# A change to a kernel

A Trainium2 kernel in raw Bass. Each change is traced through the code before it is run; then its result is given, and at the end why.

## The inputs

From the reference program:

~~~python
kernel_name = 'mk_decoder_postln_d4_seqx_r8_7cb74f'
~~~

The reference program's inputs, by name, type and shape:

~~~text
x: float32 [4, 256, 128]
ctx_768: float32 [4, 1601, 96]
mask_BxS2_bf1: bool [4, 1601]
L0_attn_WQ: float32 [128, 128]
L0_attn_WK: float32 [128, 128]
L0_attn_WV: float32 [128, 128]
L0_xattn_Wq: float32 [128, 128]
L0_xattn_Wk: float32 [96, 128]
L0_xattn_Wv: float32 [96, 128]
L0_xattn_Wo: float32 [128, 128]
L0_ffn_Ws1: float32 [128, 64]
L0_ffn_Ws2: float32 [64, 128]
L0_ffn_W1: float32 [8, 128, 64]
L0_ffn_W2: float32 [8, 64, 128]
L0_ffn_Wr: float32 [128, 8]
L1_attn_Wq: float32 [128, 128]
L1_attn_Wk: float32 [128, 128]
L1_attn_Wv: float32 [128, 128]
L1_attn_g_scale: float32 []
L1_xattn_Wq: float32 [128, 128]
L1_xattn_bq: float32 [128]
L1_xattn_Wk: float32 [96, 128]
L1_xattn_bk: float32 [128]
L1_xattn_Wv: float32 [96, 128]
L1_xattn_bv: float32 [128]
L1_ffn_router_prob: float32 [4, 256, 4]
L1_ffn_norm_w: float32 [128]
L1_ffn_norm_b: float32 [128]
L1_ffn_q_w: float32 [128, 128]
L1_ffn_q_b: float32 [128]
L1_ffn_k_w: float32 [128, 128]
L1_ffn_k_b: float32 [128]
L1_ffn_v_w: float32 [128, 128]
L1_ffn_v_b: float32 [128]
L1_ffn_o_w: float32 [128, 128]
L1_ffn_o_b: float32 [128]
L2_attn_Wq: float32 [128, 128]
L2_attn_Wk: float32 [128, 128]
L2_attn_Wv: float32 [128, 128]
L2_attn_Wo: float32 [128, 128]
L2_attn_bo: float32 [128]
L2_attn_gamma: float32 [128]
L2_attn_beta: float32 [128]
L2_xattn_Wq: float32 [128, 128]
L2_xattn_bq: float32 [128]
L2_xattn_Wk: float32 [96, 128]
L2_xattn_bk: float32 [128]
L2_xattn_Wv: float32 [96, 128]
L2_xattn_bv: float32 [128]
L2_xattn_W1: float32 [128, 256]
L2_xattn_b1: float32 [256]
L2_xattn_W2: float32 [256, 128]
L2_xattn_b2: float32 [128]
L2_ffn_gate_w: float32 [8, 128]
L2_ffn_gate_b: float32 [8]
L2_ffn_up_w: float32 [8, 408, 128]
L2_ffn_up_b: float32 [8, 408]
L2_ffn_gp_w: float32 [8, 408, 128]
L2_ffn_gp_b: float32 [8, 408]
L2_ffn_down_w: float32 [8, 128, 408]
L2_ffn_down_b: float32 [8, 128]
L3_attn_in_proj_w: float32 [4, 384, 128]
L3_attn_in_proj_b: float32 [4, 384]
L3_attn_out_proj_w: float32 [4, 128, 128]
L3_attn_out_proj_b: float32 [4, 128]
L3_attn_ffn1_w: float32 [4, 512, 128]
L3_attn_ffn1_b: float32 [4, 512]
L3_attn_ffn2_w: float32 [4, 128, 512]
L3_attn_ffn2_b: float32 [4, 128]
L3_attn_ln1_w: float32 [4, 128]
L3_attn_ln1_b: float32 [4, 128]
L3_attn_ln2_w: float32 [4, 128]
L3_attn_ln2_b: float32 [4, 128]
L3_attn_final_w: float32 [128]
L3_attn_final_b: float32 [128]
L3_xattn_Wq: float32 [128, 1024]
L3_xattn_Wk: float32 [96, 1024]
L3_xattn_Wv: float32 [96, 1024]
L3_xattn_Wo: float32 [1024, 128]
L3_xattn_bo: float32 [128]
L3_ffn_weight_q: int8 [128, 128]
L3_ffn_weight_scale: float32 [128]
L3_ffn_bias: float32 [128]
~~~

## The kernel

This version passes the check below. Parts that the changes do not touch are left out, as marked.

~~~python
from contextlib import ExitStack
import numpy as np
import concourse.bass as bass
from concourse import mybir
F32 = mybir.dt.float32
F32R = mybir.dt.float32r
BF16 = mybir.dt.bfloat16
I8 = mybir.dt.int8
U8 = mybir.dt.uint8
I32 = mybir.dt.int32
ALU = mybir.AluOpType
ACT = mybir.ActivationFunctionType
AX = mybir.AxisListType
NB, T, D = 4, 256, 128
NKEY, CD = 1601, 96
CR = CD + 2
NKT = 13
# ... lines 18 to 22 left out
CH = [0, 400, 800, 1199]
CHN = 402
# ... lines 25 to 27 left out
FE, FT, NE = 408, 102, 8
# ... lines 29 to 46 left out
    add(q=128, k=128, v=128, band=512)
    add(q=512, k=128, v=128, o=128, qv=4, lo=2, tail=1, ts=1024, kb=1, tm=128, seln=128, seld=128)
    add(s1=64, w1=512, s2=128, w2=512, r=8, idx=16)
    add(wq=128, wk=128, v=128, g=1, ts=1024, tq=1024, kc=256, seln=128, seld=128)
    add(q=128, k=128, v=128, qb=1)
    add(q=512, k=512, v=128, o=128, qv=4, kv=4, lo=2, nw=1, nb=1, mt=256, mr=256, vb=128, ob=128, seln=128, seld=128)
    add(q=128, k=128, v=128, o=128, bo=128, ga=128, be=128)
    add(q=512, k=128, v=128, qv=4, lo=2, tail=1, ts=1024, kb=1, w1=256, b1=2, w2=256, b2=128, seln=128, seld=128)
    for _ in range(2):
        add(gp=NE // 2 * FE, up=NE // 2 * FE, dn=NE // 2 * 4 * 128, gb=16, ub=16, gw=8, gwb=8, idx=16)
    for L in CAUSAL:
        own = dict(ts=1024, tq=1024, kc=256, qc=256, sl=4, cma=128, cm2=128, lo=1) if L == L3A else {}
        own.update(dict(fw=128, fb=128, qt=1024, kt=8 * CD) if L == 13 else {})
        add(q=128, k=128, v=128, o=128, qb=1, kb=1, f1=512, f2=512, f1b=4, l1w=1, l1b=1, l2w=1, l2b=1, vb=128, ob=128, f2b=128,
            seln=128, seld=128, **own)
    add(bo=128, ta=16 * CD, v=1024, o=2048, tail=1)
    add(ws=128, bi=128)
# ... lines 64 to 98 left out
class Dry:
    def matmul(self, *a, **k):
        return self
    def transpose(self, *a, **k):
        return self
    def activation(self, *a, **k):
        return self
# ... lines 106 to 113 left out
    def scalar_tensor_tensor(self, *a, **k):
        return self
    def tensor_reduce(self, *a, **k):
        return self
    def tensor_tensor_reduce(self, *a, **k):
        return self
    def reciprocal(self, *a, **k):
        return self
# ... lines 122 to 131 left out
    def then_inc(self, *a):
        return self
class Signals:
    def __init__(self, order):
        self.order, self.sems, self.value, self.total = order, {}, {}, {}
# ... lines 137 to 145 left out
    def sig(self, kind, *key):
        book, by = self.book, 16 if self.name == "sync" else 1
        self.made += 1
        self.latest = (kind, *key)
        if by == 16:
            kind = "_".join([kind, *map(str, dma_place(kind, *key))])
        kind = SHARED.get(kind, kind)
        if book.counting:
            owner, total = book.total.get(kind, (self.name, 0))
            assert owner == self.name and self.latest not in book.value, self.latest
            book.total[kind] = (owner, total + by)
            lane = kind if by == 16 else self.name
            book.value[self.latest] = (kind, total + by, lane, self.made, self.at)
            return None, by
        return book.sems[kind], by
    def tick(self):
        return self.sig(self.name + "_step", self.made)
    def wait_ge(self, kind, *key):
        book = self.book
        if book.counting:
            return
        name, value, lane, place, at = book.value[(kind, *key)]
        assert at <= self.at, (kind, key, book.order[self.at])
        if self.known.get(lane, 0) < place:
            self.known[lane] = place
            self.eng.wait_ge(book.sems[name], value)
class Plan:
    def __init__(self):
        self.order, self.chains, self.turn = [], {b: [] for b in range(NB)}, 0
        self.slot, self.ripe, self.age = 0, dict.fromkeys(range(NB), 0), {b: b for b in range(NB)}
    def go(self, n, *a):
        self.order.append((n, a))
# ... lines 178 to 185 left out
    def append(self, b, steps, rest):
        if not self.chains[b]:
            self.ripe[b], self.age[b] = self.slot + rest, self.slot
        self.chains[b] += steps
# ... lines 190 to 194 left out
    def deal(self, hidden):
        self.slot += 1
        by_age = sorted(self.chains, key=self.age.get)
        for b in by_age:
            while self.chains[b] and self.chains[b][0][0] in OFF_TENSOR and self.slot >= self.ripe[b]:
                self.take(b)
        for b in by_age:
            if self.chains[b] and self.slot >= self.ripe[b] and (hidden or self.chains[b][0][0] != "f1"):
                n = self.take(b)
                if n == "f1":
                    self.take(b)
                if n == "f2" and self.chains[b] and self.chains[b][0][0] == "st":
                    self.take(b)
                return
    def flush(self, b):
        self.order += self.chains[b]
        self.chains[b] = []
    def drain(self, beside=()):
        beside = list(beside)
        while any(self.chains.values()):
            self.pop()
            self.order += beside[:1]
            beside = beside[1:]
        self.order += beside
OFF_TENSOR = ("st", "ln", "aff13", "top", "second2", "eg2", "prob2", "norm3", "root3")
# ... lines 220 to 223 left out
def chain(L, b):
    ln = [("ln", (L, b, 0))]
    xt = [("xt", (L, b))]
    if L == 0:
        return xt + [("qk0", (b,)), ("v0", (b,)), ("s0", (b,)), ("t0", (b,)), ("av0", (b,))] + ln
# ... lines 229 to 247 stand in the diff
        return xt + vv + [("rows3", (b,)), ("norm3", (b,)), ("root3", (b,)), ("turn3", (b,))]
    return [("st", (L, b)), ("ln", (L, b, 0))] + xt + vv
def behind_heads(L, b):
    if L == 3:
        return [("ov", (L, b)), ("on3", (b,)), ("ln", (L, b, 0))]
    if L == 5:
        return [("ov", (L, b)), ("out5", (b,)), ("ln", (L, b, 1))]
    if L == 1:
        return [("ov", (L, b)), ("out1", (b,)), ("ln", (L, b, 0))]
    if L == 7:
        return [("ov", (L, b)), ("w17", (b,)), ("out7", (b,)), ("ln", (L, b, 0))]
    c = [("ov", (L, b)), ("out10", (L, b)), ("ln", (L, b, 1)), ("xt2", (L, b)), ("f1", (L, b, 0)), ("f1", (L, b, 1)),
         ("f2", (L, b))]
    if L == 13:
        c += [("ln", (L, b, 2)), ("aff13", (b,)), ("ln", (L, b, 3))]
# ... lines 263 to 267 left out
def cross_layer(p, L):
# ... lines 269 to 278 left out
    def queries(i):
        if i < 16:
            p.go("qp", *units[i])
# ... lines 282 to 304 left out
    for after in (2, 3, 4, 5) if L == 1 else (8,):
# ... lines 306 to 315 left out
    for i, (_, b, g) in enumerate(units):
# ... lines 317 to 335 left out
        queries(i + 2)
# ... lines 337 to 340 left out
        if g == 1:
            if b + 1 < NB:
                p.go("xt", L, b + 1)
            mask(b + 1)
            keys(b + 1, 0, 2)
        if g == 3 and b + 2 < NB:
            p.go("ctx", L, b + 2)
    weigh(16, -3)
    weigh(16, -2)
def wide_heads(p):
    L = 5
# ... lines 352 to 357 stand in the diff
            p.go("ms", *units[i], 0)
            p.go("ms", *units[i], 1)
# ... lines 360 to 368 stand in the diff
    most(0)
    p.go("ml", *units[0])
    for i in range(17):
        project(i + 2)
# ... lines 373 to 389 left out
def narrow_heads(p, layers):
# ... lines 391 to 394 left out
        L, b, _ = units[i]
# ... lines 396 to 423 left out
    for i in range(n + 1):
# ... lines 425 to 428 left out
        p.deal(True)
        if i:
            L, b, g = units[i - 1]
            p.go("aw", L, b, g)
# ... lines 433 to 438 stand in the diff
                    later.append((L + 1, b))
        most(i + 1, 0)
        p.deal(False)
        scores(i, 1)
        most(i + 1, 1)
        p.deal(False)
        scores(i, 0)
def last_cross(p):
    L = L3X
# ... lines 448 to 451 left out
    def ready(i):
        b, q = units[i]
        if q == 0:
            p.flush(b)
            p.go("xt", L, b)
# ... lines 457 to 521 left out
    p.chains[3] += chain(L3F, 3)
    p.drain()
def make_order():
# ... lines 525 to 528 left out
    p.go("ctx", 1, 0)
    p.go("ones", 1)
    for b in range(NB):
        p.chains[b] += chain(0, b)
    for _ in range(8):
        p.pop()
    p.drain(cross_ahead(1))
    p.go("ones_self", 3)
# ... lines 537 to 551 stand in the diff
    p.go("ones", 7)
    for b in range(NB):
        p.chains[b] += chain(6, b)
    for _ in range(4):
        p.pop()
    p.drain(cross_ahead(7))
    cross_layer(p, 7)
    p.drain()
    weights(p, 9)
    def finished(b):
        for c in range(b):
            if p.chains[c]:
                p.take(c)
        p.go("ln", 9, b, 0)
        p.append(b, before_heads(L3A, b), 0)
    p.go("ones_h")
    for b in range(NB):
        p.chains[b] += [("xt", (8, b)), ("gate", (b,)), ("top", (8, b)), ("second8", (b,)), ("comb", (b,))]
    p.drain()
    for e in range(NE):
        for b in range(NB):
# ... lines 573 to 580 left out
            if (e, b) == (NE - 3, 3):
                p.go("ones_self", L3A)
# ... lines 583 to 587 left out
    p.flush(0)
# ... lines 589 to 592 left out
    return p.order
CU = [(L, b, g) for L in CROSS for b in range(NB) for g in range(4)]
SU = [(5, b, g) for b in range(NB) for g in range(4)]
NU = [(L, b, g) for L in NARROW for b in range(NB) for g in range(4)]
XU = [(b, q) for b in range(NB) for q in range(8)]
# ... lines 598 to 613 stand in the diff
         "sc15": "p15"}
BANKS.update({n: ("E", 1) for n in ("kp", "sp", "qp", "mr", "vx")})
def banks(n, a):
    if n in ("xt", "ov") and a[0] in CROSS or n in ("out1", "w17", "out7"):
        return "E", 1
    if n == "mc" and a[0] != 3 and a[3] == 0:
        return "M", 1
    return BANKS[n]
def freed(n, a, i=None):
    if n == "av15":
        return ("o_part15", *a[:-1])
    if n == "aw":
        return ("o_self", *a)
    if n == "as":
        return ("o_self", a[0], a[1], a[2] + 1)
    if n == "av":
        return ("o_part", *a[:-1])
    if n == "t4":
# ... lines 632 to 637 stand in the diff
def decoder(nc, A, out):
    order = make_order()
    book = Signals(order)
    with ExitStack() as ctx:
        def sb(name, cols, dt=F32, rows=128):
            return ctx.enter_context(nc.sbuf_tensor(name, [rows, cols], dt))
        def ps(name, cols):
            return ctx.enter_context(nc.psum_tensor(name, [128, cols], F32))
        bank_tile = ps("banks", 7 * 512)
        a_tile = ps("heads", 512)
        wslot = [sb("wslot0", SLOT_COLS[0]), sb("wslot1", SLOT_COLS[1])]
        X = sb("X", NB * T)
        cst = sb("cst", 128 + 1)
        ident, neg_half = cst[:, 0:128], cst[:, 128:129]
        ones_row, ones_col = sb("ones_row", 128, rows=1), sb("ones_col", 1)
        identr, cmr = sb("identr", 128, F32R), sb("cmr", CHN, F32R)
        wqb, wqi, identb = sb("wqb", 128, BF16), sb("wqi", 32, I32), sb("identb", 128, BF16)
        xT_, z_, xb_, sm_ = [[sb(f"{n}{b}", c) for b in range(NB)] for n, c in (("xT", T), ("z", T), ("xb", T), ("sm", 192))]
# ... lines 656 to 659 left out
        P = sb("P", 4096)
# ... lines 661 to 675 left out
        O_ = [sb(f"O{i}", 1024) for i in range(2)]
        On_, rden_ = [sb(f"On{i}", T) for i in range(NB)], sb("rden", T)
        tmp = [sb(f"tmp{b}", 1792) for b in range(NB)]
        sel2 = tmp[0][0:8, 1536:1792].bitcast(BF16)
        tiles = {"S": ((3, 4), (5, 6)), "M": ((0,), (1,), (2,)), "S4": ((3,), (4,), (5,), (6,)),
                 "D": ((3, 4), (5, 6)), "E": ((3,), (4,), (5,), (6,)), "A": ((7,),)}
        tile_of, users_before, turn, user = {}, {}, dict.fromkeys(tiles, 0), {}
        def assign(n, a, pool, i, key):
            of = tiles[pool][turn[pool] % len(tiles[pool])]
            turn[pool] += 1
            tile_of[(n, *a, i)] = a_tile[:, :] if pool == "A" else bank_tile[:, 512 * of[0]:512 * of[-1] + 512]
            users_before[(n, *a, i)] = [done for k in of for done in user.get(k, ())]
            for k in of:
                user[k] = (key, ("slots_v", *a)) if n == "sl" else (key,)
        def place_banks():
            for n, a in order:
                if n not in BANKS:
                    continue
                pool, many = banks(n, a)
                if pool == "A":
                    if n == "aw" or a[-1] == 0 and not (n == "as" and a[2] % 2):
                        assign(n, a, pool, 0, freed(n, a))
# ... lines 698 to 706 stand in the diff
            o += COLUMN_OF[L]
            return wslot[SLOT_OF[L]][0:rows, o:o + n]
        def xrow(b):
            return X[:, b * T:(b + 1) * T]
        def v2(ap):
            return ap.rearrange("p (t d) -> p t d", t=2)
# ... lines 713 to 759 left out
        def tensor(T_):
            pe = T_.eng
            def bank(n, *a, i=0):
                for done in users_before[(n, *a, i)]:
                    T_.wait_ge(*done)
                return tile_of[(n, *a, i)]
# ... lines 766 to 775 left out
            for n, a in T_.steps():
# ... lines 777 to 780 left out
                elif n in ("xt", "xt2"):
# ... lines 782 to 784 left out
                    if normed:
                        T_.wait_ge("norm", L, b, 0 if n == "xt" else 1)
# ... lines 787 to 792 left out
                    pe.transpose(m[:, 128:256], v2(src)[:, 1, :], ident).then_inc(*T_.sig(n + "_mm", L, b))
# ... lines 794 to 806 left out
                elif n == "t0":
                    b, = a
                    T_.wait_ge("p0", b)
# ... lines 810 to 821 left out
                elif n == "kp":
                    L, b, j = a
                    T_.wait_ge("w", L)
                    T_.wait_ge("ctx", L, b)
# ... lines 826 to 828 left out
                elif n == "sp":
# ... lines 830 to 837 left out
                    pe.matmul(m[:, 0:CHN], turn_k[g][1], k_low[:, s0:s0 + CHN], start=False, stop=True).then_inc(
# ... lines 839 to 982 left out
                elif n == "sl":
                    L, b, g = a
                    hi, lo = split_qk(L, b)
# ... lines 986 to 995 left out
                    pe.matmul(mq, turn_q[g][1], lo[:, 0:256], start=False, stop=True).then_inc(*T_.sig("sl_mm", *a))
# ... lines 997 to 1086 left out
                elif n == "on3":
# ... lines 1088 to 1091 left out
                    pe.transpose(m[:, 128:256], On_[b][:, 128:256], ident).then_inc(*T_.sig("sum_mm", 3, b))
# ... lines 1093 to 1111 left out
                    rows_out(bank(n, L, b), [tmp[b][:, 256 * f:256 * f + 256] for f in range(4)],
                             [W(L, "f2")[:, 128 * f:128 * f + 128] for f in range(4)]).then_inc(*T_.sig("f2_mm", L, b))
                elif n == "q4":
                    x, m = source(4, a[0]), bank(n, *a)
# ... lines 1116 to 1121 stand in the diff
                        *T_.sig("k4_mm", *a))
                elif n == "v4":
                    b, j = a
                    m = bank(n, *a)
                    for k in range(4 * j, min(4 * j + 4, NKT)):
                        rows = min(128, NKEY - 128 * k)
                        last = pe.matmul(m[0:rows, 128 * (k % 4):128 * (k % 4) + 128], ctxs[b % 2][0:CR, 128 * k:128 * k + rows],
                                         W(4, "v", CR), start=True, stop=True)
                    last.then_inc(*T_.sig("v4_mm", *a))
                elif n == "s4":
# ... lines 1132 to 1140 stand in the diff
                    T_.wait_ge("exp4", b, i)
                    m = bank(n, *a)
# ... lines 1143 to 1149 stand in the diff
                    T_.wait_ge("p4_even", b, i, 2)
                    T_.wait_ge("p4_odd", b, i, 3)
                    T_.wait_ge("v4_copied", b, 3)
                    m = bank(n, *a)
                    pt = weights4(b)
                    for k in range(NKT):
                        rows = min(128, NKEY - 128 * k)
                        last = pe.matmul(m[:, 0:128], pt[0:rows, 128 * k:128 * k + 128], Vb[b % 2][0:rows, 128 * k:128 * k + 128],
                                         start=(k == 0), stop=(k == NKT - 1))
                    last.then_inc(*T_.sig("av4_mm", *a))
                elif n in ("q6", "v6"):
                    x = source(6, a[0])
                    rows_out(bank(n, *a), [x], [W(6, n[0])]).then_inc(*T_.sig(n + "_mm", *a))
                elif n == "k6":
                    m = bank(n, *a)
                    pe.matmul(m[:, 0:T], W(6, "k"), xT_[a[0]][:, :], start=True, stop=True).then_inc(*T_.sig("k6_mm", *a))
                elif n == "t6":
# ... lines 1167 to 1173 left out
                    pe.transpose(m[:, 384:512], tmp[b][:, 128:256], ident).then_inc(*T_.sig("t6_mm", b))
# ... lines 1175 to 1254 left out
                elif n == "v15":
                    b, q, j = a
                    T_.wait_ge("w", L3X)
                    T_.wait_ge("ctx", L3X, b)
# ... lines 1259 to 1305 left out
        def scalar(S):
            act = S.eng
            for n, a in S.steps():
# ... lines 1309 to 1351 left out
                elif n == "qp":
# ... lines 1353 to 1360 left out
                    act.activation(tqc, m[:, 0:T], ACT.Identity, bias=col).then_inc(*S.sig("q_rounded", *a))
                elif n == "sc":
# ... lines 1363 to 1368 left out
                    act.activation(p_cross(c, k, r)[:, 0:w], tile_of[(n, *a, 0)][:, 0:w], ACT.Exp, scale=C8).then_inc(
                        *S.sig("p", *a))
                elif n == "vx":
                    L, b, j = a
                    m, k0, w = tile_of[(n, *a, 0)], 4 * j, min(4, NKT - 4 * j)
                    S.wait_ge("vx_mm", *a)
# ... lines 1375 to 1383 left out
                elif n == "oc":
# ... lines 1385 to 1388 left out
                    act.copy(O_[b % 2][:, 256 * g:256 * g + 256], a_tile[:, 0:256]).then_inc(*S.sig("o_part", *a))
                elif n == "w17":
# ... lines 1391 to 1394 left out
                    act.activation(tmp[b][:, 256:512], m[:, 256:512], ACT.Relu, bias=W(7, "b1")[:, 1:2]).then_inc(
                        *S.sig("hidden7", b))
                elif n == "eg2":
                    b, = a
                    S.wait_ge("gap2", b)
                    act.activation(sm_[b][:, 162:164], sm_[b][:, 162:164], ACT.Exp).then_inc(*S.sig("exp_gap2", b))
# ... lines 1401 to 1408 left out
                elif n == "norm3":
                    S.wait_ge("norms3", *a)
                    act.activation(sm_[a[0]][:, 128:192], sm_[a[0]][:, 64:128], ACT.Sqrt).then_inc(*S.sig("roots3", *a))
# ... lines 1412 to 1423 left out
                elif n == "turn":
                    L, j = a
                    if L == L3A and j == 1:
                        S.wait_ge("slopes")
                        act.copy(P[:, 0:1024].bitcast(F32R), P[:, 1024:2048]).then_inc(*S.sig("consts"))
                elif n == "kq":
# ... lines 1430 to 1440 left out
                    else:
# ... lines 1442 to 1444 left out
                        act.activation(hi[:, 256:512], m[:, 256:512], ACT.Identity, bias=W(L, "kb")).then_inc(
# ... lines 1446 to 1457 left out
                elif n == "se":
# ... lines 1459 to 1463 left out
                    act.activation(p_narrow(u)[:, 2 * h:2 * h + 2, 0:w], tile_of[(n, *a, 0)].rearrange("p (i n) -> p i n", i=2)[:, :, 0:w],
                                   ACT.Exp, scale=1.0 if L == 3 else C8).then_inc(*S.sig("p_narrow", *a))
# ... lines 1466 to 1485 left out
                elif n == "ss":
# ... lines 1487 to 1491 left out
                    act.activation(p_self(s), tile_of[(n, *a, 0)], ACT.Exp, scale=float(128 ** -0.5)).then_inc(*S.sig("p_self", *a))
                elif n == "f1":
# ... lines 1494 to 1496 left out
                    for i in range(2):
                        f = 2 * j + i
                        last = act.activation(tmp[b][:, 256 * f:256 * f + 256], m[:, 256 * i:256 * i + 256], ACT.Gelu,
                                              bias=W(L, "f1b")[:, f:f + 1])
                    last.then_inc(*S.sig("hidden", *a))
                elif n == "q4":
# ... lines 1503 to 1505 left out
                    act.activation(O_[b % 2][:, 0:256], tile_of[(n, b, 0)][:, 0:T], ACT.Identity, bias=W(4, "qb")).then_inc(
                        *S.sig("q4_copied", b))
                elif n == "k4":
                    b, j = a
                    S.wait_ge("k4_mm", *a)
                    lo, hi = (1200 - CH[3], CHN) if j == 3 else (0, 400)
                    act.copy(tmp[b][:, CH[j] + lo:CH[j] + hi], tile_of[(n, *a, 0)][:, lo:hi]).then_inc(*S.sig("k4_copied", *a))
                elif n == "v4":
                    b, j = a
                    w, rows = min(4, NKT - 4 * j), 128 if j < 3 else NKEY - 128 * 12
                    S.wait_ge("v4_mm", *a)
                    if b >= 2:
                        S.wait_ge("av4_mm", b - 2, 1)
                    act.copy(Vb[b % 2][0:rows, 512 * j:512 * j + 128 * w], tile_of[(n, *a, 0)][0:rows, 0:128 * w]).then_inc(
                        *S.sig("v4_copied", *a))
# ... lines 1521 to 1535 stand in the diff
                    if j % 2 == 0:
                        w = 4
                        S.wait_ge("t4_mm", *a)
# ... lines 1539 to 1542 left out
                elif n == "q6":
                    b, = a
                    S.wait_ge("max_q6", b)
                    for i in range(2):
                        last = act.activation(tmp[b][:, 128 * i:128 * i + 128], tile_of[(n, b, 0)][:, 128 * i:128 * i + 128], ACT.Exp,
                                              bias=sm_[b][:, 26 + i:27 + i], accum_out=sm_[b][:, 28 + i:29 + i])
                    last.then_inc(*S.sig("exp_q6", b))
                elif n == "k6":
                    b, = a
                    S.wait_ge("max_k6", b)
                    act.activation(tmp[b][:, 256:512], tile_of[(n, b, 0)][:, 0:T], ACT.Exp, bias=sm_[b][:, 32:33],
                                   accum_out=sm_[b][:, 33:34]).then_inc(*S.sig("exp_k6", b))
# ... lines 1555 to 1560 left out
                elif n == "c6":
# ... lines 1562 to 1564 left out
                    act.activation(tmp[b][:, 1280:1408], tile_of[(n, b, 0)][:, 0:128], ACT.Identity, scale=sm_[b][:, 34:35]).then_inc(
# ... lines 1566 to 1569 left out
                elif n == "gate":
                    b, = a
                    S.wait_ge("max_gate", b)
                    for i in range(2):
                        last = act.activation(sm_[b][:, 146 + 8 * i:154 + 8 * i], tile_of[(n, b, 0)][:, 8 * i:8 * i + 8], ACT.Exp,
                                              bias=sm_[b][:, 162 + i:163 + i], accum_out=sm_[b][:, 164 + i:165 + i])
                    last.then_inc(*S.sig("exp_gate", b))
                elif n == "ex":
# ... lines 1578 to 1584 left out
                    act.activation(expert_tiles(e, b)[0][0:FT, f, :], tile_of[(n, *a, 0)][0:FT, 0:256], ACT.Identity,
                                   bias=W(L, "gb", FT)[:, c:c + 1]).then_inc(*S.sig("gate_part", *a))
# ... lines 1587 to 1601 left out
                elif n == "split":
                    b, j = a
                    S.wait_ge("ctx", L3X, b)
# ... lines 1605 to 1631 left out
                elif n == "sc15":
# ... lines 1633 to 1642 left out
                    act.activation(p_last(v, k), tile_of[(n, *a, 0)], ACT.Exp, scale=0.125).then_inc(*S.sig("p15", *a))
# ... lines 1644 to 1654 left out
        def vector(V):
            dve = V.eng
            def own():
                V.wait_ge(*V.latest)
# ... lines 1659 to 1671 left out
            def residual(n, L, b, base):
                V.wait_ge("sum_mm", L, b)
                dve.tensor_tensor(z_[b][:, :], tile_of[(n, b, 0)][:, 0:T], base, ALU.add).then_inc(*V.sig("sum_out", n, b))
                moments(z_[b][:, :], b, L, b, 0)
            for n, a in V.steps():
# ... lines 1677 to 1750 left out
                    dve.scalar_tensor_tensor(qq[:, :], hqc.bitcast(F32), W(L, "lo")[:, 0:1], tqc, ALU.mult, ALU.add).then_inc(
                        *V.sig("q_slots", *a))
# ... lines 1753 to 1765 left out
                elif n == "mr":
# ... lines 1767 to 1771 left out
                    dve.tensor_reduce(Mx[c % 2][:, :].rearrange("p (t c) -> p t c", t=2)[:, :, 0:128:32].rearrange("p t r -> p r t"),
                                      part[c % 2][:, 0:32].rearrange("p (r t c) -> p r t c", r=4, t=2), AX.X, ALU.max,
                                      negate=True).then_inc(*V.sig("row_max", *a))
# ... lines 1775 to 1836 left out
                elif n == "prob2":
                    b, = a
                    s = sm_[b]
                    dv, r1, r2, o1, o2 = s[:, 162:164], s[:, 164:166], s[:, 166:168], s[:, 30:46], s[:, 46:62]
# ... lines 1841 to 1866 left out
                elif n == "norm3":
                    b, = a
                    rows, sq, n2 = tmp[b][:, 0:512], tmp[b][:, 512:1024], sm_[b][:, 64:128]
# ... lines 1870 to 1876 left out
                elif n == "root3":
                    b, = a
                    rows, rs = tmp[b][:, 0:512], sm_[b][:, 128:192]
                    V.wait_ge("roots3", b)
                    dve.reciprocal(rs, rs).then_inc(*V.tick())
# ... lines 1882 to 1919 left out
                        dve.scalar_tensor_tensor(ks[3][:, T:5 * T], P[:, 0:1024], W(L, "lo"), P[:, 1024:2048], ALU.mult,
                                                 ALU.add).then_inc(*V.sig("turn", L))
                elif n == "kq":
                    L, b = a
                    hi, lo = split_qk(L, b)
                    V.wait_ge("kq_rounded", *a)
                    if L == 3:
                        dve.tensor_tensor(lo, tmp[b][:, 512:1024], hi.bitcast(F32), ALU.subtract).then_inc(*V.sig("kq_low", *a))
# ... lines 1928 to 1932 left out
                elif n == "mc":
# ... lines 1934 to 1940 left out
                    dve.tensor_reduce(Mx[u % 2][:, 128 * h:128 * h + 128:32], tile_of[(n, *a, 0)].rearrange("p (r n) -> p r n", n=w), AX.X,
                                      ALU.max, negate=True).then_inc(*V.sig("head_max", *a))
# ... lines 1943 to 1956 left out
                elif n == "pk":
# ... lines 1958 to 1964 left out
                    dve.scalar_tensor_tensor(kk[:, 0:T], h[:, 0:256], W(L, "lo")[:, 1:2], t[:, 0:256], ALU.mult, ALU.add).then_inc(
                        *V.sig("k_self", *a))
                    dve.scalar_tensor_tensor(t[:, 256:512], h[:, 256:512], W(L, "lo")[:, 0:1], t[:, 256:512], ALU.mult,
                                             ALU.add).then_inc(*V.tick())
# ... lines 1969 to 1973 left out
                elif n == "ms":
# ... lines 1975 to 1980 left out
                    dve.tensor_reduce(Mx5[s % 2].rearrange("p (t c) -> p t c", t=2)[:, :, 64 * r:64 * r + 1],
                                      tile_of[(n, *a, 0)].rearrange("p (t n) -> p t n", t=2), AX.X, ALU.max, negate=True).then_inc(
                        *V.sig("head_max", *a))
                elif n == "os":
# ... lines 1985 to 1994 left out
                    dve.tensor_copy(O_[b % 2][:, 256 * quad:256 * quad + 256], a_tile[:, 0:256]).then_inc(*V.sig("o_self", *a))
# ... lines 1996 to 2023 left out
                elif n == "aff13":
                    b, = a
                    z = z_[b][:, :]
# ... lines 2027 to 2031 left out
                    own()
                    dve.tensor_tensor(z, z, XO[:, b * T:b * T + T], ALU.add).then_inc(*V.tick())
                    moments(z, b, 13, b, 3)
# ... lines 2035 to 2048 stand in the diff
                        w, rows = min(4, NKT - 4 * j), 128 if j < 3 else NKEY - 128 * 12
                        V.wait_ge("t4_mm", *a)
                        if i or b >= 2:
                            V.wait_ge("av4_mm", b if i else b - 2, 1 - i)
                        dve.tensor_copy(weights4(b)[0:rows, 512 * j:512 * j + 128 * w],
                                        tile_of[(n, *a, 0)][0:rows, 0:128 * w]).then_inc(*V.sig("p4_odd", *a))
                elif n == "av4":
# ... lines 2056 to 2067 stand in the diff
                elif n == "q6":
                    b, = a
                    s, qr = sm_[b], tmp[b][:, 0:256]
                    V.wait_ge("q6_mm", b)
                    dve.tensor_reduce(s[:, 26:28], v2(tile_of[(n, b, 0)][:, 0:T]), AX.X, ALU.max, negate=True).then_inc(
                        *V.sig("max_q6", b))
                    V.wait_ge("exp_q6", b)
                    dve.reciprocal(s[:, 30:32], s[:, 28:30]).then_inc(*V.tick())
# ... lines 2076 to 2079 left out
                elif n == "k6":
                    b, = a
                    s = sm_[b]
                    V.wait_ge("k6_mm", b)
                    dve.tensor_reduce(s[:, 32:33], tile_of[(n, b, 0)][:, 0:T], AX.X, ALU.max, negate=True).then_inc(
                        *V.sig("max_k6", b))
                    V.wait_ge("exp_k6", b)
                    dve.reciprocal(s[:, 34:35], s[:, 33:34]).then_inc(*V.sig("k6_inverse", b))
# ... lines 2088 to 2100 left out
                elif n == "gate":
# ... lines 2102 to 2105 left out
                    dve.tensor_reduce(s[:, 162:164], tile_of[(n, b, 0)][:, 0:16].rearrange("p (t n) -> p t n", t=2), AX.X, ALU.max,
                                      negate=True).then_inc(*V.sig("max_gate", b))
                    V.wait_ge("exp_gate", b)
                    dve.reciprocal(s[:, 164:166], s[:, 164:166]).then_inc(*V.tick())
# ... lines 2110 to 2112 left out
                elif n == "comb":
# ... lines 2114 to 2121 left out
                    dve.reciprocal(ws, ws).then_inc(*V.tick())
# ... lines 2123 to 2163 left out
                elif n == "mx15":
                    b, q, j = a
                    v = XU.index((b, q))
                    for i in range(2):
                        at = 4 * (j // 2) + 2 * (j % 2) + i
                        V.wait_ge("mx15_mm", *a, i)
                        dve.tensor_reduce(part[v % 2][:, at:at + 1], tile_of[(n, *a, i)][:, 0:CHN], AX.X, ALU.max).then_inc(
                            *V.sig("chunk_max15", *a, i))
                elif n == "mr15":
# ... lines 2173 to 2176 left out
                    dve.tensor_reduce(row_cols(v)[:, CD:CD + 4], part[v % 2][:, 0:16].rearrange("p (a c) -> p a c", a=4), AX.X, ALU.max,
                                      negate=True).then_inc(*V.sig("row_max15", *a))
# ... lines 2179 to 2187 left out
                elif n == "out15":
# ... lines 2189 to 2192 left out
                    dve.reciprocal(rs, m[:, 256:258]).then_inc(*V.tick())
# ... lines 2194 to 2200 left out
                elif n == "quant" and a[1] == 0:
# ... lines 2202 to 2205 left out
                    dve.tensor_reduce(am, v2(xrow(b)), AX.X, ALU.max, apply_absolute_value=True).then_inc(*V.tick())
# ... lines 2207 to 2209 left out
                    dve.reciprocal(ri, sc).then_inc(*V.tick())
# ... lines 2211 to 2234 left out
        def gpsimd(G):
            pool = G.eng
            def base(b, bias, *done):
                pool.tensor_tensor(v2(xb_[b][:, :]), v2(xrow(b)), wide(bias), ALU.add).then_inc(*done)
            for n, a in G.steps():
# ... lines 2240 to 2253 left out
                        pool.memset(v_cross(i)[:, :, :, 8:9], 1.0).then_inc(*G.tick())
                        G.wait_ge(*G.latest)
                        pool.memset(v_cross(i)[0:63, NKT - 1, :, 8:9], 0.0).then_inc(*G.sig("v_ones", L, i))
                elif n == "ones_self":
# ... lines 2258 to 2269 stand in the diff
                elif n == "ones_h":
                    for b in range(NB):
                        G.wait_ge("x", 7, b)
                    pool.memset(tmp[2][96:128, 0:1024], 1.0)
                    pool.memset(tmp[3][96:128, 0:1024], 1.0).then_inc(*G.sig("h_ones"))
                elif n == "rs" or n == "ln" and a[0] not in (L3X, L3F):
                    mv, rs = sm_[a[1]][:, 12:16], sm_[a[1]][:, 16:18]
# ... lines 2277 to 2324 left out
        def sync(Y):
            sp = Y.eng
            for n, a in Y.steps():
                if n == "start":
                    sp.dma_start(cst[:, :], A["cst"]).then_inc(*Y.sig("cst"))
                    for b in range(NB):
                        sp.dma_start(v2(xrow(b)), A["x"][b].rearrange("(t p) d -> p t d", p=128)).then_inc(*Y.sig("x_in", b))
                    sp.dma_start(wqi[:, :], A["wq8"]).then_inc(*Y.sig("wq8"))
                elif n == "load":
                    L, = a
                    for b in range(NB):
                        if L == 10:
                            Y.wait_ge("acc", 3, b)
                        elif L in (12, 13, 14):
                            Y.wait_ge("x2", L - 2, b)
                        elif L == L3F:
                            Y.wait_ge("table", 3)
                            Y.wait_ge("x", 13, b)
                        elif L in BEHIND_LAYER:
                            Y.wait_ge("x", BEHIND_LAYER[L], b)
                    o, w = COLUMN_OF[L], LAY[L]["_n"]
                    sp.dma_start(wslot[SLOT_OF[L]][:, o:o + w], A[f"w{L}"]).then_inc(*Y.sig("w", L))
                elif n == "ctx":
                    L, b = a
                    if L == L3X and b >= 2:
                        Y.wait_ge("v15_mm", b - 2, 7, 3)
                        Y.wait_ge("keys15", b - 2, 3)
                    elif L == 4 and b >= 2:
                        Y.wait_ge("v4_mm", b - 2, 3)
                    elif L in CROSS and b >= 2:
# ... lines 2355 to 2361 stand in the diff
                            Y.wait_ge("x", 5, i)
                    elif L == L3X:
                        Y.wait_ge("x", 7, b + 2)
                        for i in range(NB if b else 0):
                            Y.wait_ge("x", 13, i)
                    sp.dma_start(ctxs[b % 2][0:CR, :], A["ctx"][b]).then_inc(*Y.sig("ctx", L, b))
                    if L == 1:
                        if b:
                            Y.wait_ge("x", 0, b)
                        sp.dma_start(mask_in(b)[0:1, 0:MW].bitcast(I32), A["mask"][b:b + 1, :]).then_inc(*Y.sig("mask", b))
                elif n == "store":
                    b, = a
                    Y.wait_ge("x", L3F, b)
                    sp.dma_start(out[b].rearrange("(t p) d -> p t d", p=128), v2(xrow(b))).then_inc(*Y.sig("stored", b))
            Y.wait_ge("stored", NB - 1)
# ... lines 2377 to 2379 left out
        for kind in book.total:
            book.sems[kind] = ctx.enter_context(nc.semaphore("s_" + kind))
# ... lines 2382 to 2397 left out
def pack_inputs(I):
    f = np.float32
    I = {k: np.asarray(v) for k, v in I.items()}
    A = {}
    A["x"] = np.ascontiguousarray(I["x"])
    ctx = np.zeros((NB, CR, NKEY), f)
# ... lines 2404 to 2415 left out
    def put(L, name, a, rows=None):
# ... lines 2417 to 2421 left out
        G = 128 // R
# ... lines 2423 to 2428 left out
    def blocks(d, rows, value=1.0):
# ... lines 2430 to 2455 left out
    def ctxw(w, bias=None):
# ... lines 2457 to 2489 left out
    def cross(L, p, bq=None, bk=None, bv=None, mask=False):
# ... lines 2491 to 2559 left out
        L, e = 8 + k, slice(4 * k, 4 * k + 4)
# ... lines 2561 to 2588 left out
        L = L3A + l
# ... lines 2590 to 2638 left out
~~~

## The check

Each version is built for the chip and then run in the instruction-level simulator with its race detector on. The run must end, and the outputs must be finite and agree with the reference within bounds. A version can fail by a data race, a semaphore race, a deadlock, NaN or inf, wrong values, a read of memory that it has not written, or a refusal by the build. The simulator fills memory that was never written with NaN and refuses most reads of bytes that still belong to an earlier tile. The race detector takes semaphore waits and drains, with what follows from them, as order. Queue order serves between TensorE's matmuls and transposes, except in the row-tile case below; on another engine it does not order a compute instruction's write after an earlier compute instruction's read, whatever the distance. It also counts as data races, when nothing orders them, two engines on one PSUM bank and 32-partition quadrant, reads included; two matmuls from different row tiles of one tiling mode into one bank and quadrant; and two Pool instructions in which different Q7 cores both read or both write the same 16 partitions, the cores being counted from each operand's start partition. A wait on an engine's compute instruction covers its earlier compute instructions. Most reads of SBUF or PSUM bytes last written under another tensor's name are refused, padding included.

## Change 1, to the kernel above

~~~diff
--- before.py
+++ after.py
@@ -229,19 +229,42 @@
     if L == 2:
         return (xt + [("r2", (b,)), ("h2", (b, 0)), ("top", (L, b)), ("second2", (b,)), ("eg2", (b,)), ("prob2", (b,)), ("g2", (b,))] +
                 [("h2", (b, k)) for k in range(1, 5)] + [("out2", (b,))] + ln)
-    if L == 4:
-        c = [("ctx", (L, b))] + xt + [("q4", (b,))]
-        c += [("k4", (b, i)) for i in range(4)] + [("v4", (b, i)) for i in range(4)]
-        for i in range(2):
-            c += [("s4", (b, i))] + [("t4", (b, i, j)) for j in range(4)]
-            c += [("av4", (b, i))]
-        return c + ln
     if L == 6:
         return xt + [("q6", (b,)), ("k6", (b,)), ("v6", (b,)), ("t6", (b,)), ("c6", (b,)), ("a6", (b,)),
                      ("out6", (b,)), ("ln", (L, b, 0)), ("aff6", (b,)), ("ln", (L, b, 1))]
     if L == L3F:
         return [("rs", (L3X, b, 0)), ("ln", (L3X, b, 0)), ("quant", (b, 0)), ("quant", (b, 1)), ("t16", (b,)), ("out16", (b,)),
                 ("rs", (L, b, 0)), ("ln", (L, b, 0)), ("store", (b,))]
+def context4(b):
+    return [(n, (b, j)) for j in range(4) for n in ("k4", "v4")]
+def context_layer(p):
+    tiles = [(b, i) for b in range(NB) for i in range(2)]
+    def queries(b):
+        p.go("xt", 4, b)
+        p.go("q4", b)
+    queries(0)
+    for u, (b, i) in enumerate(tiles):
+        p.go("s4", b, i)
+        if i == 0 and b + 1 < NB:
+            queries(b + 1)
+        p.deal(False)
+        if u:
+            weigh4(p, *tiles[u - 1])
+        if i == 0 and b in (1, 2):
+            p.go("ctx", 4, b + 1)
+            p.order += context4(b + 1)
+            if b == 1:
+                p.go("ones_self", 5)
+        p.deal(False)
+    weigh4(p, NB - 1, 1)
+def weigh4(p, b, i):
+    for j in range(4):
+        p.go("t4", b, i, j)
+        if j == 1:
+            p.deal(False)
+    p.go("av4", b, i)
+    if i:
+        p.append(b, [("ln", (4, b, 0))] + before_heads(5, b), 1)
 def before_heads(L, b):
     xt, vv = [("xt", (L, b))], [("vv", (L, b))]
     if L == 3:
@@ -352,6 +375,8 @@
     units = [(L, b, g) for b in range(NB) for g in range(4)]
     def project(i):
         if i < 16:
+            if i % 4 == 0:
+                p.flush(i // 4)
             p.go("pj", *units[i])
     def most(i):
         if i < 16:
@@ -360,9 +385,7 @@
     def weigh(i, k):
         if i >= 0:
             p.go("as", *units[i], k)
-    for b in range(NB):
-        p.chains[b] += before_heads(L, b)
-    p.drain()
+    p.flush(0)
     for i in range(2):
         project(i)
         p.go("pk", *units[i])
@@ -433,6 +456,9 @@
             p.go("os", L, b, g)
             if g == 3:
                 p.append(b, behind_heads(L, b), 2)
+                if L == 3 and b < 2:
+                    p.go("ctx", 4, b)
+                    p.append(b, context4(b), 1)
                 if L + 1 in layers and L + 1 in loaded:
                     p.append(b, before_heads(L + 1, b), 1)
                 elif L + 1 in layers:
@@ -537,15 +563,9 @@
     cross_layer(p, 1)
     narrow_heads(p, (3,))
     p.drain()
-    for b in (0, 1):
-        p.chains[b] += chain(4, b)
-    p.drain()
-    for b in (2, 3):
-        p.chains[b] += chain(4, b)
-    p.drain()
     weights(p, 6)
     weights(p, 7)
-    p.go("ones_self", 5)
+    context_layer(p)
     wide_heads(p)
     p.drain()
     p.go("ctx", 7, 0)
@@ -598,16 +618,16 @@
 X_TO_Z = [(5, 0), (13, 2)] + [(L, n) for L in CAUSAL for n in (0, 1)]
 Z_TO_Z = [(6, 0)]
 BANKS = {"sc": ("M", 1), "ss": ("S", 1), "sc15": ("S4", 1), "mx": ("D", 1), "mx15": ("M", 2), "av": ("A", 1), "as": ("A", 1), "aw": ("A", 1), "mc": ("S", 1), "se": ("S", 1),
-         "av15": ("A", 1), "s4": ("S", 1)}
+         "av15": ("A", 1), "s4": ("S", 2)}
 BANKS.update({n: ("M", 1) for n in (
     "xt", "xt2", "qk0", "v0", "s0", "t0", "av0", "vv", "pj", "ms", "ml", "kq", "sl", "mt", "ov", "on3", "out1",
-    "w17", "out7", "r2", "h2", "g2", "out2", "rows3", "turn3", "q4", "k4", "v4", "s4b", "s4c", "t4", "av4", "q6", "k6", "v6", "t6", "c6",
+    "w17", "out7", "r2", "h2", "g2", "out2", "rows3", "turn3", "q4", "k4", "v4", "t4", "av4", "q6", "k6", "v6", "t6", "c6",
     "a6", "out5", "out6", "gate", "ex", "down", "out10", "f1", "f2", "tab", "qp15", "mr15", "v15", "out15", "t16", "out16")})
 FREED = {"xt": "xT", "xt2": "xT2", "qk0": "qk0_copied", "v0": "v0_copied", "s0": "scores0", "t0": "p0_copied", "kp": "keys_low", "sp": "keys", "qp": "q_rounded", "mx": "chunk_max", "mr": "q_max", "vx": "values", "vv": "values_self", "ms": "head_max",
          "mc": "head_max", "mt": "q_max_narrow", "kq": "kq_low", "sl": "slots", "se": "p_narrow", "ml": "q_max_self", "ov": "heads_out", "on3": "sum_out", "out1": "sum_out", "out5": "sum_out",
          "out6": "sum_out", "out7": "sum_out", "out2": "sum_out", "out16": "sum_out", "av0": "sum_out", "out10": "x1",
          "w17": "hidden7", "r2": "logits2", "h2": "relu2", "g2": "gates2", "rows3": "rows3_copied", "turn3": "qk3", "q4": "q4_copied",
-         "k4": "k4_copied", "v4": "v4_copied", "s4": "exp4", "s4b": "exp4", "s4c": "exp4", "t4": "p4_copied", "av4": "sum_out4",
+         "k4": "k4_copied", "v4": "v4_copied", "s4": "exp4", "t4": "p4_copied", "av4": "sum_out4",
          "q6": "exp_q6", "k6": "exp_k6", "v6": "v6_copied", "t6": "t6_copied", "c6": "c6_copied", "a6": "a6_copied",
          "gate": "exp_gate", "ex": "product", "down": "acc", "f1": "hidden", "f2": "x2", "tab": "table", "qp15": "q_split",
          "mx15": "chunk_max15", "mr15": "q_max15", "v15": "values15", "out15": "acc15", "t16": "q16_copied", "sc": "p", "ss": "p_self",
@@ -632,6 +652,8 @@
         return ("p4_odd" if a[2] % 2 else "p4_even", *a)
     if n == "pj":
         return ("kq_high", *a)
+    if n == "s4":
+        return ("exp4", *a)
     if FREED[n] == "sum_out":
         return ("sum_out", n, *a)
     return (FREED[n], *a) if i is None else (FREED[n], *a, i)
@@ -698,9 +720,6 @@
                     continue
                 for i in range(many):
                     assign(n, a, pool, i, freed(n, a, i if many > 1 else None))
-                if n == "s4":
-                    assign("s4b", a, "M", 0, freed("s4b", a))
-                    assign("s4c", a, "M", 0, freed("s4c", a))
         place_banks()
         def W(L, name, rows=128):
             o, n = LAY[L][name]
@@ -1116,6 +1135,7 @@
                     pe.matmul(m[:, 0:T], W(4, "q"), x, start=True, stop=True).then_inc(*T_.sig("q4_mm", *a))
                 elif n == "k4":
                     b, j = a
+                    T_.wait_ge("w", 4)
                     T_.wait_ge("ctx", 4, b)
                     m = bank(n, *a)
                     pe.matmul(m[:, 0:CHN], W(4, "k", CR), ctxs[b % 2][0:CR, CH[j]:CH[j] + CHN], start=True, stop=True).then_inc(
@@ -1132,9 +1152,9 @@
                     b, i = a
                     T_.wait_ge("q4_copied", b)
                     T_.wait_ge("k4_copied", b, 3)
-                    ab, c_, d_ = bank(n, *a), bank("s4b", *a), bank("s4c", *a)
-                    for j, m in enumerate((ab[:, 0:512], ab[:, 512:1024], c_, d_)):
-                        pe.matmul(m[:, 0:CHN], O_[b % 2][:, 128 * i:128 * i + 128], tmp[b][:, CH[j]:CH[j] + CHN], start=True,
+                    for j in range(4):
+                        m = bank(n, *a, i=j // 2)[:, 512 * (j % 2):512 * (j % 2) + CHN]
+                        pe.matmul(m, O_[b % 2][:, 128 * i:128 * i + 128], tmp[b][:, CH[j]:CH[j] + CHN], start=True,
                                   stop=True).then_inc(*T_.sig("s4_mm", *a, j))
                 elif n == "t4":
                     b, i, j = a
@@ -1143,7 +1163,7 @@
                     for k in range(4 * j, min(4 * j + 4, NKT)):
                         rows = min(128, NKEY - 128 * k)
                         last = pe.transpose(m[0:rows, 128 * (k % 4):128 * (k % 4) + 128],
-                                            P[:, 2048 * (b % 2) + 128 * k:2048 * (b % 2) + 128 * k + rows], ident)
+                                            P[:, 2048 * i + 128 * k:2048 * i + 128 * k + rows], ident)
                     last.then_inc(*T_.sig("t4_mm", *a))
                 elif n == "av4":
                     b, i = a
@@ -1521,15 +1541,14 @@
                 elif n == "s4":
                     b, i = a
                     S.wait_ge("max4", b, i)
-                    if i or b >= 2:
-                        S.wait_ge("t4_mm", b if i else b - 2, 1 - i, 3)
-                    bk = [tile_of[("s4", *a, 0)][:, 0:512], tile_of[("s4", *a, 0)][:, 512:1024], tile_of[("s4b", *a, 0)],
-                          tile_of[("s4c", *a, 0)]]
+                    if b:
+                        S.wait_ge("t4_mm", b - 1, i, 3)
+                    bk = [tile_of[("s4", *a, j // 2)][:, 512 * (j % 2):512 * (j % 2) + 512] for j in range(4)]
                     for j in range(4):
                         lo, w = (1, 401) if j == 3 else (0, 400)
-                        p0 = 2048 * (b % 2) + CH[j] + lo
-                        last = act.activation(P[:, p0:p0 + w], bk[j][:, lo:lo + w], ACT.Exp, bias=sm_[b][:, 18:19],
-                                              accum_out=sm_[b][:, 104 + j:105 + j])
+                        p0 = 2048 * i + CH[j] + lo
+                        last = act.activation(P[:, p0:p0 + w], bk[j][:, lo:lo + w], ACT.Exp, bias=sm_[b][:, 18 + i:19 + i],
+                                              accum_out=sm_[b][:, 104 + 8 * i + j:105 + 8 * i + j])
                     last.then_inc(*S.sig("exp4", *a))
                 elif n == "t4":
                     b, i, j = a
@@ -2035,14 +2054,13 @@
                 elif n == "s4":
                     b, i = a
                     s = sm_[b]
-                    bk = [tile_of[("s4", *a, 0)][:, 0:512], tile_of[("s4", *a, 0)][:, 512:1024], tile_of[("s4b", *a, 0)],
-                          tile_of[("s4c", *a, 0)]]
+                    bk = [tile_of[("s4", *a, j // 2)][:, 512 * (j % 2):512 * (j % 2) + 512] for j in range(4)]
                     for j in range(4):
                         V.wait_ge("s4_mm", *a, j)
-                        last = dve.tensor_reduce(s[:, 100 + j:101 + j], bk[j][:, 0:CHN], AX.X, ALU.max)
+                        last = dve.tensor_reduce(s[:, 100 + 8 * i + j:101 + 8 * i + j], bk[j][:, 0:CHN], AX.X, ALU.max)
                     last.then_inc(*V.tick())
                     own()
-                    dve.tensor_reduce(s[:, 18:19], s[:, 100:104], AX.X, ALU.max, negate=True).then_inc(*V.sig("max4", *a))
+                    dve.tensor_reduce(s[:, 18 + i:19 + i], s[:, 100 + 8 * i:104 + 8 * i], AX.X, ALU.max, negate=True).then_inc(*V.sig("max4", *a))
                 elif n == "t4":
                     b, i, j = a
                     if j % 2:
@@ -2056,12 +2074,12 @@
                     b, i = a
                     s = sm_[b]
                     V.wait_ge("exp4", *a)
-                    dve.tensor_reduce(s[:, 24:25], s[:, 104:108], AX.X, ALU.add).then_inc(*V.tick())
-                    own()
-                    dve.reciprocal(s[:, 24:25], s[:, 24:25]).then_inc(*V.tick())
+                    dve.tensor_reduce(s[:, 24 + i:25 + i], s[:, 104 + 8 * i:108 + 8 * i], AX.X, ALU.add).then_inc(*V.tick())
+                    own()
+                    dve.reciprocal(s[:, 24 + i:25 + i], s[:, 24 + i:25 + i]).then_inc(*V.tick())
                     own()
                     V.wait_ge("av4_mm", *a)
-                    dve.scalar_tensor_tensor(v2(z_[b][:, :])[:, i, :], tile_of[(n, *a, 0)][:, 0:128], s[:, 24:25],
+                    dve.scalar_tensor_tensor(v2(z_[b][:, :])[:, i, :], tile_of[(n, *a, 0)][:, 0:128], s[:, 24 + i:25 + i],
                                              v2(xrow(b))[:, i, :], ALU.mult, ALU.add).then_inc(*V.sig("sum_out4", *a))
                     if i:
                         moments(z_[b][:, :], b, 4, b, 0)
@@ -2258,12 +2276,13 @@
                     L, = a
                     for b in range(NB):
                         if L == 5:
-                            G.wait_ge("x", 4, b)
+                            G.wait_ge("x", 3, b)
                         if L == L3A:
                             G.wait_ge("x", 5, b)
                             G.wait_ge("h_ones")
                         d = 16 if L == 5 else 8
                         if L == 5 and b == 3:
+                            G.wait_ge("v4_mm", 2, 3)
                             pool.memset(ctxs[0][:, 0:512], 0.0)
                             pool.memset(ks[3][:, 0:1024].bitcast(F32), 0.0)
                         pool.memset(v_self(L, b)[:, :, :, d:d + 1], 1.0).then_inc(*G.sig("v_ones_self", L, b))
@@ -2355,7 +2374,8 @@
                         Y.wait_ge("kp_mm", L, b - 2, 3)
                         Y.wait_ge("vx_mm", L, b - 2, 3)
                     elif L == 4:
-                        Y.wait_ge("x", 1, b + 2)
+                        Y.wait_ge("kp_mm", 1, b + 2, 3)
+                        Y.wait_ge("vx_mm", 1, b + 2, 3)
                     elif L == 7:
                         Y.wait_ge("v4_mm", b + 2, 3)
                         for i in range(0 if b else NB):
~~~

### Trace

1. Hunks in order.
   - `chain` loses layer 4. `context4`, `context_layer` and `weigh4` are new.
   - `wide_heads` flushes chain b before its projections.
   - `narrow_heads` issues `ctx 4` and k4/v4 for b = 0, 1 inside layer 3.
   - `make_order` puts loads 6 and 7 before layer 4, and `ones_self 5` inside it.
   - `BANKS["s4"]` becomes S×2. s4b and s4c go, and `freed` gains an s4 case.
   - PE k4 waits on w 4. P halves go by i.
   - sm_ columns become 18+i, 24+i, 100+8i+j and 104+8i+j.
   - Pool waits on x 3 and v4_mm(2,3).
   - `ctx 4` waits on kp_mm and vx_mm of layer 1.

2. Order by hand.
   - u=0: queries(0), s4(0,0), xt/q4(1).
   - u=1: s4(0,1), then weigh (0,0).
   - u=2: s4(1,0), xt/q4(2), weigh (0,1), ctx(4,2), k4/v4(2,0..3), ones_self 5.
   - u=4: s4(2,0), xt/q4(3), weigh (1,1), ctx(4,3), k4/v4(3).
   - u=6: s4(3,0), weigh (2,1). u=7: s4(3,1), weigh (3,0). The tail is weigh (3,1).
   - Keys of b=2 are ready before s4(2,0) and keys of b=3 before s4(3,0). `assert at <= self.at` holds for these waits.

3. PSUM. Can s4 overwrite a live bank? Pool S has (3,4) and (5,6), so s4 takes both, i=0 then i=1. `tile_of[(n,*a,j//2)]` gives j=0,1 the first pair and j=2,3 the second. Each matmul writes 402 fp32 columns, inside one bank. `freed` returns ("exp4", b, i) for both, the name that scalar signals. exp4 follows max4, so the Vector reads are over too. `bank("s4", i=0/1)` waits on those users. k4, v4, t4, av4, xt and q4 rotate over banks 0–2 with copy signals.

4. P. s4(b,i) writes 2048·i + [0,1601). The earlier reader is t4(b-1,i), and `if b: S.wait_ge("t4_mm", b - 1, i, 3)` covers it. For b=0 the earlier PE readers belong to layer 3. PE matmuls complete in issue order, so max4, from s4_mm, stands after them. t4 reads at `2048 * i`, matching the writer. Segments 0–400, 400–800, 800–1200 and 1200–1601 fill every column the transposes read.

5. sm_ statistics. s4(b,1) now runs before av4(b,0). Would its sums replace the first tile's? Columns 104–107 against 112–115, maxima 100–103 against 108–111, bias 18 against 19, inverse 24 against 25: all separate. Layer 6 starts at 26 and the norm uses 0–17. Layer 3's n2 at 64:128 overlaps 100–115, but its square roots were awaited through roots3 long before x(3,b). Hidden uses of 19 and 25 are not printed.

6. O_ and queries. q4(b+1) writes `O_[(b+1)%2]` while s4(b-1,1) read it. s4(b-1,1) stands before q4(b+1) on PE, and the copy needs q4's result, so q4_mm covers the read. For b=0 and 1 the copy follows all layer 3 PE work.

7. ctxs. ctx(4,0) waits for kp_mm(1,2,3) and vx_mm(1,2,3), ctx(4,1) for b=3: the last layer 1 readers shown. The old wait was only x(1,b+2), so no layer 3 use was guarded before either. ctx(4,2) waits v4_mm(0,3), which includes k4(0,3) earlier on PE. The Pool memset of `ctxs[0][:, 0:512]` now needs v4_mm(2,3). context4(2) is in the order before it, so that wait resolves and comes after the last layer 4 reader of ctxs[0].

8. tmp[b] and Vb during layer 3. k4(0,j) writes `tmp[0]` up to 1601 while b=1..3 still run layer 3. The printed layer 3 reads of tmp are indexed by b, and k4(b) follows ov and on3 of that b in its chain. Vector's `lo` subtract was awaited by PE for sl, so k4_mm comes later. `sel2` at tmp[0][0:8,1536:1792] overlaps 1536:1601; its users are left out. The name points to layer 2, finished by then, but no line proves it. v4(2,·) waits av4_mm(0,1), which u=2 issued just before. v4(3,·) has av4(1,1) likewise.

9. v_self and ks[3]. vv(5,0) enters chain 0 at weigh (0,1), and ones_self 5 is emitted before the next `deal`, so the ones precede vv in the order. v_self(3) was initialised before layer 1 began, so it lives apart from the cross buffers. Pool also clears `ks[3][:, 0:1024]` after x 3 only. Do layer 4's `weights4` lie there? Its definition is left out. If they do, this is a race. The printed lines show no such alias: keys are in tmp, values in Vb, probabilities in P.

10. Loads 6 and 7 now precede layer 4. If BEHIND_LAYER held 4, the assertion would refuse at build. Column widths give layer 1 + layer 3 ≈ 5260 and an expert layer ≈ 5360, so 6 and 7 may well replace 1 and 3. The map is left out. The new PE wait on w 4 covers k4, and v4(b,0) follows k4(b,0).

11. Chains into wide heads. flush(0) and `p.flush(i // 4)` put ln(4,b), xt(5,b) and vv(5,b) before pj(5,b,0). av4 of every tile precedes wide_heads. xT_[b] is rewritten by xt(5,b) only after q4(b), on PE order. z_[b] gets both halves before moments at i=1.

12. The removed drains took no semaphore wait beyond those replaced above. The printed dependencies point backwards in the order, so no cycle appears. The riskiest new access is Pool's early memset. For ctxs[0] it is closed by `G.wait_ge("v4_mm", 2, 3)`; for ks[3] it rests on an unseen layout. The forecast is a pass, with a data race as the main alternative.

Verdict before the run: it passes the check (chance of passing: 73 in 100).

### Result

The version passed the check.

## Why change 1 passed

A near version failed with a data race:

~~~text
RaceCondition: Single-core race (core 0)
READ(wslot0) without proper synchronization with prior op WRITE(wslot0) that updates s_w_a to 32, but this READ only waited on s_w_a >= 16. The prior op is SDMA packets on HWDGE queue of SP (qSPDynamicHW) engines 0,1,2,3,4,5,6,7,8,9,10,11,12,13,14,15 (#14 on engine 0).
Prior Instruction I-30573 :  SP DMACopy wait:S[s_x]>=4 out=[dt.float32@wslot0_set:[[5376, 128], [1, 385]]] in=[dt.float32@in_w4_set:[[385, 128], [1, 385]]] queue=qSPDynamicHW mode=Copy oob_is_err=True cce_op=AluOpType.bypass single_packet=False ant_dge_precooked=True  update:S[s_w_a]+=16
[cut]
~~~

From that version to this one:

~~~diff
--- before.py
+++ after.py
@@ -1136,4 +1136,5 @@
                 elif n == "k4":
                     b, j = a
+                    T_.wait_ge("w", 4)
                     T_.wait_ge("ctx", 4, b)
                     m = bank(n, *a)
~~~

The place most easily broken is the first read of layer 4's weights. In the old `chain`, `q4` preceded every `k4` of its batch. Now `narrow_heads` issues `context4(b)` for `b < 2` during layer 3, while `queries(0)` comes only in `context_layer`. So `k4` is the first TensorE reader of `W(4, ...)`. `T_.wait_ge("w", 4)` keeps this right. `v4` has no weight wait of its own; it follows `k4` in `context4`, on the same in-order TensorE queue, after that wait.

The near version lacks exactly that line. Its message names the SP DMA of `in_w4` into `wslot0`, 385 columns, which is q, k, v at 128 each plus `qb` 1. That load brings `s_w_a` to 32, and the reader had waited only for 16, an earlier load's value. The message cuts off the reader; likely it is the first `k4` matmul. The deciding rule, that a wait for an earlier load's count does not order a read after a later load's write, comes from the message. The Trainium skill's DMA page likewise says that landed data is known only from the full completion increment.

In the kernel before the change, `q4` came first. Its weight wait is probably in the left-out `source`, which is likely what protected `k4` there.

On a chip. No chip run of this version is shown, and a pass in the simulator leaves that open.

The trace in hindsight. Step 10 met the deciding line: "The new PE wait on w 4 covers k4". It did not say that `k4` had become the first reader, and step 12 ranked the Pool memset as riskier.
Step 9 is false in "clears `ks[3][:, 0:1024]` after x 3 only": `G.wait_ge("v4_mm", 2, 3)` stands before both memsets.
Step 9 is also wrong in "v_self(3) was initialised before layer 1 began": `p.go("ctx", 1, 0)`, `p.go("ones", 1)` and `p.drain(cross_ahead(1))` stand before `p.go("ones_self", 3)` in the order; only `cross_layer(p, 1)` comes after it.
Step 10's "an expert layer ≈ 5360" is 16 too low: 1632 + 1632 + 2048 + 64 = 5376, the row step in the message.
Steps 5, 8, 9 and 10 rested on left-out lines for other `sm_` uses, `sel2`, `weights4` and the slot map. The pass settles in the simulator that these raise no race or build refusal; it does not show the layouts.

To carry over. When a step is moved ahead of the step that used to run first on its engine, check that it carries its own wait for each DMA load it reads, weights included, or follows a wait on its engine from which that load's completion follows, since the earlier step's wait no longer precedes it.
